# Local-attention phase: rebalanced Vector/GpSimd tile plan (products in groups of three, softmax charged as one block) and ring-slot indexing that allows odd tile counts per head

A Trainium2 kernel in raw Bass, reviewed for correctness before it was run.

## The reference

~~~python
import numpy as np
import jax
import jax.numpy as jnp
def _softmax(x, axis=-1):
    return jax.nn.softmax(x, axis=axis)
def _gelu(x):
    return jax.nn.gelu(x, approximate=True)
def _silu(x):
    return jax.nn.silu(x)
def _sigmoid(x):
    return jax.nn.sigmoid(x)
def _layernorm(x, axis=-1, eps=1e-05):
    m = jnp.mean(x, axis=axis, keepdims=True)
    v = jnp.var(x, axis=axis, keepdims=True)
    return (x - m) / jnp.sqrt(v + eps)
def _scatter_add(tgt, idx, src, axis=0):
    return tgt.at[idx].add(src)
def _segment_sum(src, seg, n):
    return jax.ops.segment_sum(src, seg, n)
kernel_name = 'mk_conv_preact_d2_conv_nchw256_r4_98800e'
def setup_inputs(seed: int=0):
    np.random.seed(seed)
    _w = jnp.asarray
    def _rec_inputs():
        import jax
        import jax.numpy as jnp
        _gk = jax.random.key(seed)
        x = -8.268e-05 + 0.9999 * jax.random.normal(jax.random.fold_in(_gk, 1), (16, 64, 56, 56), jnp.float32)
        return x
    x = _rec_inputs()
    def _L0_conv_setup():
        import jax, jax.numpy as jnp
        import numpy as np
        B, C, H, W = (16, 64, 56, 56)
        HEADS, DH, WS = (16, 16, 7)
        EPS = 1e-06
        key = jax.random.key(seed)
        k1, k2, k3 = jax.random.split(key, 3)
        return {'x': jax.random.normal(k1, (B, C, H, W), jnp.float32), 'bn_gamma': jnp.ones((C,), jnp.float32), 'bn_beta': jnp.zeros((C,), jnp.float32), 'bn_mean': jnp.zeros((C,), jnp.float32), 'bn_var': jnp.ones((C,), jnp.float32), 'qk_w': jax.random.normal(k2, (2 * C, C), jnp.float32) * 0.02, 'v_w': jax.random.normal(k3, (C, C), jnp.float32) * 0.02}
    _L0_conv_all = _L0_conv_setup()
    _L0_conv_in = {k: v for k, v in _L0_conv_all.items() if k in ('bn_gamma', 'bn_beta', 'bn_mean', 'bn_var', 'qk_w', 'v_w')}
    del _L0_conv_all
    def _L1_conv_setup():
        import jax, jax.numpy as jnp
        import numpy as np
        KSIZE = 5
        PAD = 2
        DILATE = 1
        STRIDE = 1
        NHEADS = 8
        def extract_patches(x, ksize=KSIZE, pad=PAD, dilate=DILATE, stride=STRIDE):
            N, D, H, W = x.shape
            xp = jnp.pad(x, ((0, 0), (0, 0), (pad, pad), (pad, pad)))
            Ho = (H + 2 * pad - dilate * (ksize - 1) - 1) // stride + 1
            Wo = (W + 2 * pad - dilate * (ksize - 1) - 1) // stride + 1
            slices = []
            for i in range(ksize):
                for j in range(ksize):
                    r0, c0 = (i * dilate, j * dilate)
                    slices.append(xp[:, :, r0:r0 + (Ho - 1) * stride + 1:stride, c0:c0 + (Wo - 1) * stride + 1:stride])
            return jnp.stack(slices, axis=2)
        key = jax.random.key(seed)
        k1, k2 = jax.random.split(key)
        N, D, H, W = (8, 64, 56, 56)
        outC = 64
        x = jax.random.normal(k1, (N, D, H, W), dtype=jnp.float32)
        w_out = jax.random.normal(k2, (outC, D), dtype=jnp.float32) * (1.0 / np.sqrt(D))
        b_out = jnp.zeros((outC,), dtype=jnp.float32)
        return {'x': x, 'w_out': w_out, 'b_out': b_out}
    _L1_conv_all = _L1_conv_setup()
    _L1_conv_in = {k: v for k, v in _L1_conv_all.items() if k in ('w_out', 'b_out')}
    del _L1_conv_all
    return {'x': x, 'L0_conv_bn_gamma': _L0_conv_in['bn_gamma'], 'L0_conv_bn_beta': _L0_conv_in['bn_beta'], 'L0_conv_bn_mean': _L0_conv_in['bn_mean'], 'L0_conv_bn_var': _L0_conv_in['bn_var'], 'L0_conv_qk_w': _L0_conv_in['qk_w'], 'L0_conv_v_w': _L0_conv_in['v_w'], 'L1_conv_w_out': _L1_conv_in['w_out'], 'L1_conv_b_out': _L1_conv_in['b_out']}
def reference(x, L0_conv_bn_gamma, L0_conv_bn_beta, L0_conv_bn_mean, L0_conv_bn_var, L0_conv_qk_w, L0_conv_v_w, L1_conv_w_out, L1_conv_b_out):
    import jax
    import jax.numpy as jnp
    def _L0_conv_ref(x, bn_gamma, bn_beta, bn_mean, bn_var, qk_w, v_w):
        import jax, jax.numpy as jnp
        import numpy as np
        B, C, H, W = (16, 64, 56, 56)
        HEADS, DH, WS = (16, 16, 7)
        EPS = 1e-06
        Bb, Cc, Hh, Ww = x.shape
        scale = DH ** (-0.5)
        inv = bn_gamma / jnp.sqrt(bn_var + EPS)
        xn = (x - bn_mean[:, None, None]) * inv[:, None, None] + bn_beta[:, None, None]
        n1, n2 = (Hh // WS, Ww // WS)
        t = xn.reshape(Bb, Cc, WS, n1, WS, n2).transpose(0, 3, 5, 2, 4, 1)
        tok = t.reshape(Bb * n1 * n2, WS * WS, Cc)
        qk = (tok @ qk_w.T).reshape(-1, WS * WS, 2, HEADS, DH)
        q = qk[:, :, 0].transpose(0, 2, 1, 3)
        k = qk[:, :, 1].transpose(0, 2, 1, 3)
        attn = jax.nn.softmax(jnp.einsum('bhqd,bhkd->bhqk', q, k) * scale, axis=-1)
        v = jax.nn.relu(tok @ v_w.T).reshape(-1, WS * WS, HEADS, DH).transpose(0, 2, 1, 3)
        o = jnp.einsum('bhqk,bhkd->bhqd', attn, v)
        o = o.transpose(0, 2, 1, 3).reshape(Bb, n1, n2, WS, WS, Cc)
        out = o.transpose(0, 5, 3, 1, 4, 2).reshape(Bb, Cc, Hh, Ww)
        return out
    def _L1_conv_ref(x, w_out, b_out):
        import jax, jax.numpy as jnp
        import numpy as np
        KSIZE = 5
        PAD = 2
        DILATE = 1
        STRIDE = 1
        NHEADS = 8
        def extract_patches(x, ksize=KSIZE, pad=PAD, dilate=DILATE, stride=STRIDE):
            N, D, H, W = x.shape
            xp = jnp.pad(x, ((0, 0), (0, 0), (pad, pad), (pad, pad)))
            Ho = (H + 2 * pad - dilate * (ksize - 1) - 1) // stride + 1
            Wo = (W + 2 * pad - dilate * (ksize - 1) - 1) // stride + 1
            slices = []
            for i in range(ksize):
                for j in range(ksize):
                    r0, c0 = (i * dilate, j * dilate)
                    slices.append(xp[:, :, r0:r0 + (Ho - 1) * stride + 1:stride, c0:c0 + (Wo - 1) * stride + 1:stride])
            return jnp.stack(slices, axis=2)
        N, D, H, W = x.shape
        K2 = KSIZE * KSIZE
        hdim = D // NHEADS
        patches = extract_patches(x)
        p = patches.reshape(N, NHEADS, hdim, K2, H, W)
        q = x.reshape(N, NHEADS, hdim, 1, H, W)
        scores = (p * q).sum(axis=2, keepdims=True)
        att = jax.nn.softmax(scores, axis=3)
        out = (p * att).sum(axis=3).reshape(N, D, H, W)
        out = jnp.einsum('ndhw,od->nohw', out, w_out) + b_out[None, :, None, None]
        return out
    def _gn(v, G=32, eps=1e-05):
        B_, C_, H_, W_ = v.shape
        g = v.reshape(B_, G, C_ // G, H_, W_)
        m = jnp.mean(g, axis=(2, 3, 4), keepdims=True)
        s = jnp.var(g, axis=(2, 3, 4), keepdims=True)
        return ((g - m) / jnp.sqrt(s + eps)).reshape(v.shape)
    def _ln_c(v, eps=1e-06):
        m = jnp.mean(v, axis=1, keepdims=True)
        s = jnp.var(v, axis=1, keepdims=True)
        return (v - m) / jnp.sqrt(s + eps)
    def _ln_t(v, eps=1e-05):
        m = jnp.mean(v, axis=-1, keepdims=True)
        s = jnp.var(v, axis=-1, keepdims=True)
        return (v - m) / jnp.sqrt(s + eps)
    def _to_tokens(v):
        B_, C_, H_, W_ = v.shape
        return v.reshape(B_, C_, H_ * W_).transpose(0, 2, 1)
    def _from_tokens(t, like):
        B_, C_, H_, W_ = like.shape
        return t.transpose(0, 2, 1).reshape(B_, C_, H_, W_)
    x = x + _L0_conv_ref(_gn(x), L0_conv_bn_gamma, L0_conv_bn_beta, L0_conv_bn_mean, L0_conv_bn_var, L0_conv_qk_w, L0_conv_v_w)
    x = x + _L1_conv_ref(_gn(x), L1_conv_w_out, L1_conv_b_out)
    return x
_drawn_inputs = setup_inputs
def setup_inputs(seed=0):
    import zlib
    import numpy as np
    out = dict(_drawn_inputs(seed))
    spreads = {'L0_conv_bn_gamma': (1.0, 0.6),
     'L0_conv_bn_beta': (0.0, 0.8),
     'L0_conv_bn_mean': (0.0, 0.8),
     'L0_conv_bn_var': (1.0, 0.6),
     'L1_conv_b_out': (0.0, 0.1)}
    factors = {'L0_conv_qk_w': 8.0, 'L0_conv_v_w': 3.025}
    for name, (base, spread) in spreads.items():
        noise = np.random.default_rng([zlib.crc32(name.encode()), seed]).standard_normal(out[name].shape)
        drawn = base * np.exp(spread * noise) if base else spread * noise
        out[name] = jnp.asarray(drawn.astype(out[name].dtype))
    for name, factor in factors.items():
        out[name] = (out[name] * factor).astype(out[name].dtype)
    return out
~~~

## The kernel before

This version passed the check below.

Parts that the change does not touch are left out, as marked.

~~~python
from contextlib import ExitStack
import concourse.bass as bass
from concourse import mybir
F32 = mybir.dt.float32
ALU = mybir.AluOpType
ACT = mybir.ActivationFunctionType
AX_X = mybir.AxisListType.X
P = 128
B, C, H, W = 16, 64, 56, 56
HW = H * W
BP = B // 2
BANK = 512
WS = 7
NI = H // WS
S = WS * WS
SP = 64
ELT = 4 * S
UT = 2 * ELT
HEADS_R = 8
UNITS = BP * NI
VW = 48
ATT_SCALE = 16 ** -0.5
BN_EPS = 1e-6
GN_EPS = 1e-5
KS = 5
R = 2
RG = 8
GR = H // RG
HR = GR + 2 * R
WP = W + 2 * R
HALO = HR * WP
RAW = HR * W
PIX = GR * W
LH = 8
HD = C // LH
NK = KS * KS
CH = HD // 2
TILE = CH * (GR + R) * (W + R)
HALF_PLANE = [(0, 0), (0, 1), (0, 2)] + [(dy, dx) for dy in (1, 2) for dx in range(-2, 3)]
ALL_SHIFTS = [(dy, dx) for dy in range(-2, 3) for dx in range(-2, 3)]
def slot_of(dy, dx):
    return (dy + R) * KS + dx + R
def region(dy, dx):
    rows = GR + dy
    c0 = min(R, R - dx)
    return R - dy, rows, c0, W + abs(dx)
def segments(rows, cols):
    if rows * cols <= BANK:
        return [(0, rows)]
    half = (rows + 1) // 2
    return [(0, half), (half, rows)]
DVE_SLOTS, POOL_SLOTS = 2, 2
S_TILES = len(HALF_PLANE)
MAX_PARTS, SUB_PARTS = 4, KS
RATES = {"dve": (1.04, 80.0), "pool": (2.15, 150.0)}
GROUP = 4
SCORES_FROM, SCORES_TO = 4e3, 90e3
def plan(scores, values):
    s = [("s", t, a) for t in range(S_TILES) for a in range(2)] if scores else []
    v = [list(range(NK)), list(range(NK))] if values else [[], []]
    at, order, n_s = {"dve": 0.0, "pool": 0.0}, [], len(s)
    softmax = 2 * MAX_PARTS + SUB_PARTS + 1 if scores else 0
    while s or v[0] or v[1]:
        who = "dve" if at["dve"] <= at["pool"] else "pool"
        rate, fixed = RATES[who]
        half = 0 if v[0] else 1
        due = (n_s - len(s)) * (SCORES_TO - SCORES_FROM) < n_s * (at[who] - SCORES_FROM)
        if s and (due or not v[half]):
            _, t, a = s.pop(0)
            _, rows, _, cols = region(*HALF_PLANE[t])
            cost = CH * rows * cols * rate + fixed
            if who == "dve":
                cost += CH * rows * cols * rate / 2 + fixed
            task = ("s", t, a, who == "dve")
        else:
            n = GROUP if who == "dve" else 1
            ks, v[half] = tuple(v[half][:n]), v[half][n:]
            cost = (2 * len(ks) - 1) * (CH * PIX * rate + fixed)
            task = ("v", half, ks)
        at[who] += cost
        order.append([at[who], who, task])
        if who == "dve" and not s and softmax:
            at["dve"] += 2.4e3
            softmax -= 1
    first_half = max([o[0] for o in order if o[2][:2] == ("v", 0)], default=0)
    latest = 0
    for o in sorted(order, key=lambda o: o[2][1:3] if o[2][0] == "s" else (99, o[2][1])):
        if o[2][0] == "s":
            o[0] = latest = max(latest, o[0])
        elif o[2][1] == 1:
            o[0] = max(o[0], first_half + 1)
    order.sort(key=lambda o: o[0])
    return [(who, task) for _, who, task in order]
FULL, ONLY_S, ONLY_V = plan(True, True), plan(True, False), plan(False, True)
def count(tiles, who):
    return sum(1 for w, _ in tiles if w == who)
def links(tiles):
    return sum((1 if t[0] == "s" else 2 * len(t[2]) - 2) for w, t in tiles if w == "dve")
assert count(FULL, "dve") % DVE_SLOTS == 0 and count(FULL, "pool") % POOL_SLOTS == 0
def before(j, number):
    if isinstance(j, int) and j == 0:
        return 0
    return (j - 1) * number(FULL) + number(ONLY_S)
def tiles_before(j, who):
    return before(j, lambda tiles: count(tiles, who))
def slot(j, n, who, slots):
    first = 0 if isinstance(j, int) and j == 0 else count(ONLY_S, who)
    return (first + n) % slots
def build(nc, x, bn_gamma, bn_beta, bn_mean, bn_var, qk_w, v_w, w_out, b_out, out):
    x1_flat = nc.dram_tensor("x1_dram", (1, 2 * C * BP * HW + 2 * R * W), F32).ap()
    x1_dram = x1_flat[0:1, R * W:R * W + 2 * C * BP * HW].rearrange("o (p bp n) -> p (o bp) n", p=2 * C, bp=BP)
    attn_dram = nc.dram_tensor("attn_dram", (2, C, BP, RG, PIX), F32).ap()
    x_rows = x.rearrange("(bp b2) c h w -> (b2 c) bp (h w)", b2=2)
    out_rows = out.rearrange("(bp b2) c h w -> (b2 c) bp (h w)", b2=2)
    attn_rows = attn_dram.rearrange("b2 c bp rg n -> (b2 c) bp (rg n)")
    with ExitStack() as ctx:
        def sem(name):
            return ctx.enter_context(nc.semaphore(name))
        consts = ctx.enter_context(nc.sbuf_tensor("consts", [P, 2400], F32))
        arena = ctx.enter_context(nc.sbuf_tensor("arena", [P, 50400], F32))
        PS = ctx.enter_context(nc.psum_tensor("PS", [P, 8, BANK], F32))
        used = [0, 0]
        def const(n):
            used[0] += n
            assert used[0] <= 2400
            return consts[:, used[0] - n:used[0]]
        def room(n):
            used[1] += n
            assert used[1] <= 50400, used[1]
            return arena[:, used[1] - n:used[1]]
        ident = const(P)
        pair_mean = const(P)
# ... lines 133 to 145 left out
        edge_ones = const(2 * 16)
        edge = const(2)
        pair_T = const(P)
        row_par = const(2 * C)
        no_rows = const(R * W)
        t_scale, t_bias, t_tmp = const(BP), const(BP), const(BP)
        xs = room(BP * HW).rearrange("p (b n) -> p b n", b=BP)
        tok = [room(UT) for _ in range(2)]
        qk_sb = [[room(UT + SP) for _ in range(2)] for _ in range(2)]
        v_ch = [room(2 * 4 * SP).rearrange("p (e r s) -> p e r s", e=2, r=4) for _ in range(2)]
        k_bd = [room(2 * HEADS_R * S).rearrange("p (r h s) -> p r h s", r=2, h=HEADS_R) for _ in range(4)]
        v_bd = [[room(16 * VW).rearrange("p (g n) -> p g n", n=VW) for _ in range(2)] for _ in range(2)]
        probs = [room(HEADS_R * SP).rearrange("p (h s) -> p h s", s=SP) for _ in range(4)]
        row_max = [room(HEADS_R) for _ in range(2)]
        probs_T = [room(4 * P).rearrange("p (j n) -> p j n", j=4) for _ in range(2)]
        rden = [room(HEADS_R) for _ in range(2)]
        o_tok = [room(2 * 2 * 2 * C).rearrange("p (e u b c) -> p e u b c", b=2, e=2, u=2) for _ in range(2)]
        res = [room(UT) for _ in range(2)]
        window_end = used[1]
        assert used[1] <= 50400
        used[1] = 0
        raw = [room(CH * RAW).rearrange("p (c n) -> p c n", c=CH) for _ in range(2)]
        xh = [room(HD * HALO).rearrange("p (c h w) -> p c h w", c=HD, h=HR) for _ in range(2)]
        sc = [room(NK * PIX).rearrange("p (k n) -> p k n", k=NK) for _ in range(2)]
        dve_ring = [room(TILE) for _ in range(DVE_SLOTS)]
        dve_extra = [room(CH * PIX) for _ in range(2)]
        pool_ring = [room(TILE) for _ in range(POOL_SLOTS)]
        smax = room(PIX)
        lsum = room(PIX)
        lden = [room(PIX) for _ in range(2)]
        o_loc = room(CH * PIX).rearrange("p (c n) -> p c n", c=CH)
        used[1] = 0
        x1_in = [room(HW) for _ in range(3)]
        at_in = [room(HW) for _ in range(3)]
        fin = [room(HW) for _ in range(2)]
        x_loaded = [sem(f"x_loaded{i}") for i in range(BP)]
        par_loaded = sem("par_loaded")
        w_zeroed = sem("w_zeroed")
        masks_ready = sem("masks_ready")
        bufs_zeroed = sem("bufs_zeroed")
        w_transposed = sem("w_transposed")
        wT_ready = sem("wT_ready")
        st = sem("st")
        gn_in = sem("gn_in")
        gn_out = sem("gn_out")
        sq_in = sem("sq_in")
        sq_out = sem("sq_out")
        affine_ready = sem("affine_ready")
        tok_ready = sem("tok_ready")
        proj_done = sem("proj_done")
        proj_copied = sem("proj_copied")
# ... lines 197 to 221 left out
        xh_ready = sem("xh_ready")
        dprod = sem("dprod")
        dprod_used = sem("dprod_used")
        pprod = sem("pprod")
        pprod_used = sem("pprod_used")
        dlink = sem("dlink")
        sc_copied = sem("sc_copied")
# ... lines 229 to 240 left out
        def unit_pixels(u):
            off = (u // NI) * HW + (u % NI) * W
            first = arena[:, off:off + 1] if isinstance(u, int) else arena[:, bass.ds(off, 1)]
            return bass.AP(first.tensor, first.offset, [list(first.ap[0]), [1, NI], [NI * W, WS], [NI, WS]])
        def of_pair(t, u):
            return t[:, u // NI:u // NI + 1] if isinstance(u, int) else t[:, bass.ds(u // NI, 1)]
        def residue(buf, e, r):
            return buf[:, e * ELT + r:e * ELT + r + 4 * (SP - 1) + 1:4]
        def units(eng, unit, peel=1):
            for u in range(peel):
# ... lines 251 to 256 left out
        def heads(eng, iteration, looped=LH - 2):
            iteration(0, 0, True, False, ONLY_S)
            iteration(1, 1, True, True, FULL)
            with eng.Fori(0, looped // 2) as i:
# ... lines 261 to 265 left out
        def multiply(eng, task, jp, buf):
            if task[0] == "s":
# ... lines 268 to 270 left out
                X = xh[jp][:, a * CH:(a + 1) * CH]
# ... lines 272 to 275 left out
            X = xh[1 - jp][:, half * CH:(half + 1) * CH]
# ... lines 277 to 285 left out
        def await_sums(eng, j, tiles, match):
            last = max(n for n, (_, t) in enumerate(tiles) if match(t))
            who = tiles[last][0]
            eng.wait_ge(dprod_used if who == "dve" else pprod_used,
                        tiles_before(j, who) + count(tiles[:last + 1], who))
        def await_pixels(eng, j, a):
            eng.wait_ge(xh_ready, 2 * j + a + 1)
        @block.sync
        def _(sp):
# ... lines 295 to 324 left out
            for j in range(2):
                for a in range(2):
                    if j:
                        sp.wait_ge(xh_ready, a + 1)
                    load_half(j, a)
            def iteration(j, jp, do_s, do_v, tiles):
                for a in range(2):
                    if do_v:
# ... lines 333 to 352 left out
        def _(pool):
# ... lines 354 to 361 left out
            nc.gpsimd.memset(head_mask, 1.0).then_inc(masks_ready, 1)
            pool.wait_ge(masks_ready, 1)
            nc.gpsimd.affine_select(out=ident, in_=ident, compare_op=ALU.not_equal, fill=1.0, base=0,
                                    pattern=[[-1, P]], channel_multiplier=1)
# ... lines 366 to 368 left out
            for n in range(2):
# ... lines 370 to 372 left out
                nc.gpsimd.affine_select(out=edge_ones[:, n * 16:(n + 1) * 16], in_=edge_ones[:, n * 16:(n + 1) * 16],
                                        compare_op=ALU.not_equal, fill=0.0, base=-(RG - 1) * n,
                                        pattern=[[-RG, 16]], channel_multiplier=1)
            slots = head_mask.rearrange("p (j h) -> p j h", h=2)
            nc.gpsimd.affine_select(out=slots, in_=slots, compare_op=ALU.is_ge, fill=0.0, base=0,
                                    pattern=[[-16, 4], [-64, 2]], channel_multiplier=1).then_inc(masks_ready, 1)
            pool.wait_ge(masks_ready, 2)
            for n in range(2):
                nc.gpsimd.affine_select(out=row_sel[:, n * C:(n + 1) * C], in_=row_sel[:, n * C:(n + 1) * C],
                                        compare_op=ALU.is_ge, fill=0.0, base=RG - 1 - RG * BP * n, pattern=[[-1, C]],
                                        channel_multiplier=RG)
            nc.gpsimd.affine_select(out=groups, in_=groups, compare_op=ALU.is_ge, fill=0.0, base=1,
                                    pattern=[[2, C], [0, 2]], channel_multiplier=-1)
            nc.gpsimd.affine_select(out=slots, in_=slots, compare_op=ALU.is_ge, fill=0.0, base=15,
                                    pattern=[[16, 4], [64, 2]], channel_multiplier=-1).then_inc(masks_ready, 1)
            pool.wait_ge(masks_ready, 3)
            for u in range(2):
                for b2 in range(2):
# ... lines 391 to 395 left out
            i.then_inc(bufs_zeroed, 1)
            pool.wait_ge(bufs_zeroed, 1)
            for u in range(2):
                for e in range(2):
# ... lines 400 to 409 left out
            def add_residual(u, up):
                pool.wait_ge(res_ready, 2 * u + 2)
                v = unit_pixels(u)
                nc.gpsimd.tensor_tensor(v, v, res[up].rearrange("p (i a c) -> p i a c", i=NI, a=WS),
                                        ALU.add).then_inc(added, 1)
            def unit(u, up, first, last):
                for k in range(4):
                    if k % 2 == 0:
                        pool.wait_ge(proj_copied, 3 * u + k // 2 + 1)
                    if not first:
                        pool.wait_ge(s_done, 4 * u + k - 3)
                    expand_keys(k, up)
                    if k == 1 and not (isinstance(u, int) and u < 2):
                        add_residual(u - 2, up)
            units(pool, unit, peel=2)
            add_residual(UNITS - 2, 0)
            add_residual(UNITS - 1, 1)
            pool.wait_ge(x1_stored, 16 * BP)
            for q in xh:
                nc.gpsimd.memset(q[:, :, :, 0:R], 0.0)
                i = nc.gpsimd.memset(q[:, :, :, R + W:WP], 0.0)
            i.then_inc(pads_zeroed, 1)
            pool.wait_ge(pads_zeroed, 1)
            def iteration(j, jp, do_s, do_v, tiles):
                n, done = 0, tiles_before(j, "pool")
                seen = set()
                if do_v:
                    pool.wait_ge(lexp_done, SUB_PARTS * j)
                for who, task in tiles:
                    if who != "pool":
                        continue
                    if task[0] == "s" and task[2] not in seen:
                        seen.add(task[2])
                        await_pixels(pool, j, task[2])
                    if not (isinstance(j, int) and j == 0 and n < POOL_SLOTS):
                        pool.wait_ge(pprod_used, done + n + 1 - POOL_SLOTS)
                    (o, a, b), = multiply(pool, task, jp, pool_ring[slot(j, n, "pool", POOL_SLOTS)])
                    nc.gpsimd.tensor_tensor(o, a, b, ALU.mult).then_inc(pprod, 1)
                    n += 1
            heads(pool, iteration)
        @block.scalar
        def _(act):
            act.wait_ge(wT_ready, 1)
            nc.scalar.activation(bn_inv, bn_off, ACT.Sqrt).then_inc(sq_out, 1)
            act.wait_ge(sq_in, 1)
            nc.scalar.activation(g_dev, g_std, ACT.Sqrt).then_inc(sq_out, 1)
            act.wait_ge(affine_ready, 1)
            act.wait_ge(bufs_zeroed, 2)
            def gather(u, up):
                nc.scalar.activation(tok[up].rearrange("p (i a c) -> p i a c", i=NI, a=WS), unit_pixels(u),
                                     ACT.Identity, bias=of_pair(t_bias, u), scale=of_pair(t_scale, u)
                                     ).then_inc(tok_ready, 1)
            def copy_qk(u, up, b2):
                act.wait_ge(proj_done, 3 * u + b2 + 1)
                nc.scalar.activation(qk_sb[up][b2][:, 0:UT], PS[:, 0, 0:UT], ACT.Copy).then_inc(proj_copied, 1)
            def copy_v(u, up):
                act.wait_ge(proj_done, 3 * u + 3)
                nc.scalar.activation(v_ch[up][:, :, :, 0:S], PS[:, 0, 0:UT].rearrange("p (e s r) -> p e r s", e=2, r=4),
                                     ACT.Relu).then_inc(proj_copied, 1)
            def place_values(u, up, e):
                act.wait_ge(vtr_done, 2 * u + e + 1)
# ... lines 471 to 475 left out
            def exponentials(n, k):
                act.wait_ge(sub_done, n + 1)
                nc.scalar.activation(probs[k][:, :, 0:S], probs[k][:, :, 0:S], ACT.Exp,
                                     scale=ATT_SCALE).then_inc(exp_done, 1)
            def copy_transposed(n, k, ready=True):
                act.wait_ge(pt_done, n + 1)
                if not (isinstance(n, int) and n < 2):
                    act.wait_ge(pv_done, n - 1)
                nc.scalar.activation(probs_T[k % 2].rearrange("p j n -> p (j n)"), PS[:, 4 + k % 2, :],
# ... lines 485 to 488 left out
            copy_v(0, 0)
            def unit(u, up, first, last):
                for k in range(4):
                    n = 4 * u + k
                    if not (first and k == 0):
                        copy_transposed(n - 1, (k - 1) % 4)
                    exponentials(n, k)
                    if k < 2:
                        place_values(u, up, k)
                    if not last:
                        if k == 0:
                            gather(u + 1, 1 - up)
                        elif k < 3:
                            copy_qk(u + 1, 1 - up, k - 1)
                        else:
                            copy_v(u + 1, 1 - up)
            units(act, unit)
# ... lines 506 to 509 left out
            def param(n, c):
                return row_par[:, n * C + c:n * C + c + 1] if isinstance(c, int) else \
                    row_par[:, bass.ds(n * C + c, 1)]
            def normalise_half(j, jp, a):
                act.wait_ge(raw_loaded[a], 32 * (j + 1))
                for c in range(CH):
                    chan = j * HD + a * CH + c
                    i = nc.scalar.activation(xh[jp][:, a * CH + c, :, R:R + W],
                                             raw[a][:, c, :].rearrange("p (h w) -> p h w", w=W),
                                             ACT.Identity, bias=param(1, chan), scale=param(0, chan))
                i.then_inc(scaled, 1)
                act.wait_ge(scaled, 2 * j + a + 1)
                for n, h in enumerate((0, R + GR)):
                    rows = xh[jp][:, a * CH:(a + 1) * CH, h:h + R, R:R + W]
                    i = nc.scalar.activation(rows, rows, ACT.Copy, scale=edge[:, n:n + 1])
                i.then_inc(xh_ready, 1)
            def copy_scores(j, jp, t, tiles):
                await_sums(act, j, tiles, lambda task: task[:2] == ("s", t))
                dy, dx = HALF_PLANE[t]
                r0, rows, c0, cols = region(dy, dx)
# ... lines 530 to 540 left out
                i.then_inc(sc_copied, 1)
            def iteration(j, jp, do_s, do_v, tiles):
                if not do_s:
                    return
# ... lines 545 to 548 left out
                else:
                    act.wait_ge(dprod, tiles_before(j, "dve"))
                    act.wait_ge(pprod, tiles_before(j, "pool"))
                for t in range(S_TILES):
                    copy_scores(j, jp, t, tiles)
                more = do_v and not (isinstance(j, int) and j + 1 >= LH)
                if more:
                    await_sums(act, j, tiles, lambda task: task[:2] == ("v", 0))
                    normalise_half(j + 1, 1 - jp, 0)
                for m in range(SUB_PARTS):
                    act.wait_ge(lsub_done, SUB_PARTS * j + m + 1)
                    v = sc[jp][:, m * KS:(m + 1) * KS, :].rearrange("p k n -> p (k n)")
                    nc.scalar.activation(v, v, ACT.Exp).then_inc(lexp_done, 1)
                if more:
                    await_sums(act, j, tiles, lambda task: task[:2] == ("v", 1))
                    normalise_half(j + 1, 1 - jp, 1)
            heads(act, iteration, LH - 4)
        @block.vector
        def _(dve):
# ... lines 568 to 633 left out
            def order_tokens(u, up):
# ... lines 635 to 637 left out
                for e in range(2):
                    src = PS[:, 7, e * 2 * P:(e + 1) * 2 * P].rearrange("p (h r s) -> p h r s", h=2, r=2)[:, :, :, 0:S]
                    dst = res[up][:, e * ELT:(e + 1) * ELT].rearrange("p (s r h) -> p h r s", r=2, h=2)
                    nc.vector.tensor_copy(dst, src).then_inc(res_ready, 1)
            def unit(u, up, first, last):
                for k in range(4):
                    n = 4 * u + k
                    subtract_max(n, k)
                    if not (first and k < 2):
                        normalise(n - 2, (k - 2) % 4, up if k >= 2 else 1 - up)
                    if k == 3 and not first:
                        order_tokens(u - 1, 1 - up)
                    if k == 3 and not (isinstance(u, int) and u < 3):
                        unit_stats(u - 3)
            def unit_stats(u):
                s = chunk_stats[:, 6 * u:6 * u + 6] if isinstance(u, int) else chunk_stats[:, bass.ds(6 * u, 6)]
                nc.vector.bn_stats(s, unit_pixels(u)).then_inc(x1_stats, 1)
            units(dve, unit, peel=3)
# ... lines 656 to 667 left out
            dve.wait_ge(pads_zeroed, 1)
            def norm_half(j, jp, a, tiles):
                await_sums(dve, j, tiles, lambda task: task[:2] == ("v", a))
                if not (isinstance(j, int) and j == 1 and a == 0):
                    dve.wait_ge(o_stored, 64 * (j - 1) + 32 * a)
                nc.vector.tensor_tensor(o_loc, PS[:, 4:8, 0:PIX],
                                        lden[1 - jp].unsqueeze(1).to_broadcast([P, CH, PIX]),
                                        ALU.mult).then_inc(out_norm, 1)
            def softmax_steps(j, jp):
                w = PIX // MAX_PARTS
                for m in range(MAX_PARTS):
                    def step_max(m=m):
                        if m == 0:
                            dve.wait_ge(sc_copied, S_TILES * (j + 1))
                        nc.vector.tensor_reduce(smax[:, m * w:(m + 1) * w],
                                                sc[jp][:, :, m * w:(m + 1) * w].rearrange("p k n -> p n k"),
                                                AX_X, ALU.max).then_inc(lmax_done, 1)
                    yield step_max
                for m in range(SUB_PARTS):
                    def step_sub(m=m):
                        if m == 0:
                            dve.wait_ge(lmax_done, MAX_PARTS * (j + 1))
                        v = sc[jp][:, m * KS:(m + 1) * KS, :]
                        nc.vector.tensor_tensor(v, v, smax.unsqueeze(1).to_broadcast([P, KS, PIX]),
                                                ALU.subtract).then_inc(lsub_done, 1)
                    yield step_sub
                for m in range(MAX_PARTS):
                    def step_sum(m=m):
                        if m == 0:
                            dve.wait_ge(lexp_done, SUB_PARTS * (j + 1))
                        nc.vector.tensor_reduce(lsum[:, m * w:(m + 1) * w],
                                                sc[jp][:, :, m * w:(m + 1) * w].rearrange("p k n -> p n k"),
                                                AX_X, ALU.add).then_inc(lsum_done, 1)
                    yield step_sum
                def step_inverse():
                    dve.wait_ge(lsum_done, MAX_PARTS * (j + 1))
                    nc.vector.reciprocal(lden[jp], lsum).then_inc(lden_done, 1)
                yield step_inverse
            def iteration(j, jp, do_s, do_v, tiles):
                n, done = 0, tiles_before(j, "dve")
                linked = before(j, links)
                seen = set()
                soft = list(softmax_steps(j, jp)) if do_s else []
                last_s = max([i for i, (_, t) in enumerate(tiles) if t[0] == "s"], default=0)
                last_v0 = max([i for i, (_, t) in enumerate(tiles) if t[0] == "v" and t[1] == 0], default=0)
                if do_v:
                    dve.wait_ge(lden_done, j)
                for i, (who, task) in enumerate(tiles):
                    if do_v and i == last_v0 + 3:
                        norm_half(j, jp, 0, tiles)
                    if do_s and i > last_s + 1 and soft:
                        soft.pop(0)()
                    if who != "dve":
                        continue
                    if task[0] == "s" and task[2] not in seen:
                        seen.add(task[2])
                        await_pixels(dve, j, task[2])
                    if not (isinstance(j, int) and j == 0 and n < DVE_SLOTS):
                        dve.wait_ge(dprod_used, done + n + 1 - DVE_SLOTS)
                    buf = dve_ring[slot(j, n, "dve", DVE_SLOTS)]
                    ops = multiply(dve, task, jp, buf)
                    if task[0] == "s":
                        _, rows, _, cols = region(*HALF_PLANE[task[1]])
                        w = CH // 2 * rows * cols
                        nc.vector.tensor_tensor(*ops[0], ALU.mult).then_inc(dlink, 1)
                        linked += 1
                        dve.wait_ge(dlink, linked)
                        nc.vector.tensor_tensor(buf[:, 0:w], buf[:, 0:w], buf[:, w:2 * w], ALU.add).then_inc(dprod, 1)
                    elif len(ops) == 1:
                        nc.vector.tensor_tensor(*ops[0], ALU.mult).then_inc(dprod, 1)
                    else:
                        total = buf[:, 0:CH * PIX]
                        nc.vector.tensor_tensor(*ops[0], ALU.mult).then_inc(dlink, 1)
                        dve.wait_ge(dprod, done + n)
                        nc.vector.tensor_tensor(*ops[1], ALU.mult).then_inc(dlink, 1)
                        linked += 2
                        summed = linked
                        for m in range(1, len(ops)):
                            if m + 1 < len(ops):
                                if m > 1:
                                    dve.wait_ge(dlink, summed)
                                nc.vector.tensor_tensor(*ops[m + 1], ALU.mult).then_inc(dlink, 1)
                                linked += 1
                            dve.wait_ge(dlink, summed)
                            i = nc.vector.tensor_tensor(total, total, dve_extra[m % 2], ALU.add)
                            if m + 1 < len(ops):
                                i.then_inc(dlink, 1)
                                linked += 1
                                summed = linked
                            else:
                                i.then_inc(dprod, 1)
                    n += 1
                for s in soft:
                    s()
                if do_v:
                    norm_half(j, jp, 1, tiles)
            heads(dve, iteration)
            for bp in range(BP):
# ... lines 766 to 776 left out
        def _(pe):
# ... lines 778 to 788 left out
            def project_qk(u, up, b2):
                if b2 == 0:
                    pe.wait_ge(tok_ready, u + 1)
                if not (isinstance(u, int) and u == 0 and b2 == 0):
                    pe.wait_ge(proj_copied, 3 * u + b2)
                nc.tensor.matmul(PS[:, 0, 0:UT], wqk_T[b2], tok[up], start=True, stop=True).then_inc(proj_done, 1)
# ... lines 795 to 797 left out
            def transpose_v(u, up, e):
                pe.wait_ge(proj_copied, 3 * u + 3)
                if not (isinstance(u, int) and u == 0 and e == 0):
                    pe.wait_ge(vbd_ready, 2 * u + e)
                for r in range(2):
                    i = nc.tensor.transpose(PS[:, 1, r * P:(r + 1) * P],
                                            v_ch[up][:, e, 2 * r:2 * r + 2, :].rearrange("p r s -> p (r s)"), ident)
                i.then_inc(vtr_done, 1)
            def scores(n, k, up):
                b2, e = k // 2, k % 2
                pe.wait_ge(kbd_ready, n + 1)
                if not (isinstance(n, int) and n < 2):
                    pe.wait_ge(sub_done, n - 1)
                for r in range(2):
# ... lines 812 to 814 left out
            def transpose_probs(n, k):
                pe.wait_ge(exp_done, n + 1)
                if not (isinstance(n, int) and n < 2):
                    pe.wait_ge(pt_copied, n - 1)
                for j in range(4):
# ... lines 820 to 822 left out
            def weigh_values(n, k, up, vbd):
                b2, e = k // 2, k % 2
                pe.wait_ge(pt_copied, n + 1)
                pe.wait_ge(vbd_ready, vbd)
                if not (isinstance(n, int) and n == 0):
                    pe.wait_ge(norm_done, n)
                for j in range(4):
# ... lines 830 to 833 left out
            def transpose_output(u, up):
                pe.wait_ge(norm_done, 4 * u + 4)
                if not (isinstance(u, int) and u == 0):
                    pe.wait_ge(res_ready, 2 * u)
                for e in range(2):
# ... lines 839 to 844 left out
            project_v(0, 0)
            def unit(u, up, first, last):
                for k in range(4):
                    n = 4 * u + k
                    scores(n, k, up)
                    if k < 2:
                        transpose_v(u, up, k)
                    if not (first and k == 0):
                        transpose_probs(n - 1, (k - 1) % 4)
                    if not (first and k < 2):
                        m = (k - 2) % 4
                        weigh_values(n - 2, m, up if k >= 2 else 1 - up,
                                     2 * u + m % 2 + 1 - (0 if k >= 2 else 2))
                    if not last:
                        if k in (1, 2):
                            project_qk(u + 1, 1 - up, k - 1)
                        elif k == 3:
                            project_v(u + 1, 1 - up)
                    if k == 3 and not first:
                        transpose_output(u - 1, 1 - up)
            units(pe, unit)
            transpose_probs(4 * UNITS - 1, 3)
            for k in (2, 3):
                weigh_values(4 * UNITS - 4 + k, k, 1, 2 * UNITS)
            transpose_output(UNITS - 1, 1)
            pair_means(1)
            pe.wait_ge(pair_ready, 1)
            nc.tensor.transpose(PS[0:2 * BP, 1, 0:P], g_pair, ident).then_inc(sel_done, 1)
            pe.wait_ge(pair_ready, 2)
            for n in range(2):
                for b2 in range(2):
                    i = nc.tensor.matmul(PS[b2 * C:(b2 + 1) * C, 2, n * C:(n + 1) * C], row_sel[0:2 * BP, n * C:(n + 1) * C],
                                         pair_T[0:2 * BP, b2 * C:(b2 + 1) * C], start=True, stop=True)
            i.then_inc(sel_done, 1)
            def iteration(j, jp, do_s, do_v, tiles):
                made = {"dve": tiles_before(j, "dve"), "pool": tiles_before(j, "pool")}
                n = {"dve": 0, "pool": 0}
                vs = [[t for _, t in tiles if t[0] == "v" and t[1] == a] for a in range(2)]
                for who, task in tiles:
                    ring, slots, ready, used_up = (dve_ring, DVE_SLOTS, dprod, dprod_used) if who == "dve" else \
                        (pool_ring, POOL_SLOTS, pprod, pprod_used)
                    buf = ring[slot(j, n[who], who, slots)]
                    n[who] += 1
                    pe.wait_ge(ready, made[who] + n[who])
                    if task[0] == "s":
                        _, t, a, folded = task
                        chans = CH // 2 if folded else CH
                        _, rows, _, cols = region(*HALF_PLANE[t])
                        if a == 0 and not (isinstance(j, int) and j == 0 and t < 2):
                            pe.wait_ge(sc_copied, S_TILES * j + t - 1)
                        for c in range(chans):
                            for s, (lo, hi) in enumerate(segments(rows, cols)):
                                i = nc.tensor.matmul(
                                    PS[:, 2 * (t % 2) + s, 0:(hi - lo) * cols], ident,
                                    buf[:, (c * rows + lo) * cols:(c * rows + hi) * cols],
                                    start=(a == 0 and c == 0), stop=(a == 1 and c == chans - 1))
                        i.then_inc(used_up, 1)
                    else:
                        _, half, ks = task
                        first, last = task == vs[half][0], task == vs[half][-1]
                        if first and not (isinstance(j, int) and j == 1 and half == 0):
                            pe.wait_ge(out_norm, 2 * (j - 1) + half)
                        for c in range(CH):
                            i = nc.tensor.matmul(PS[:, 4 + c, 0:PIX], ident, buf[:, c * PIX:(c + 1) * PIX],
                                                 start=first, stop=last)
                        i.then_inc(used_up, 1)
            heads(pe, iteration)
            for bp in range(BP):
# ... lines 913 to 920 left out
_INS = ["x", "L0_conv_bn_gamma", "L0_conv_bn_beta", "L0_conv_bn_mean", "L0_conv_bn_var", "L0_conv_qk_w",
        "L0_conv_v_w", "L1_conv_w_out", "L1_conv_b_out"]
def kernel(**inputs):
# ... lines 924 to 929 left out
    for name in _INS:
        a = _np.ascontiguousarray(inputs[name])
        arrays[f"in_{name}_dram"] = a
        args.append(nc.dram_tensor(f"in_{name}_dram", a.shape, _mybir.dt.from_np(a.dtype), kind="ExternalInput").ap())
    args.append(nc.dram_tensor("out_dram", (B, C, H, W), _mybir.dt.float32, kind="ExternalOutput").ap())
    build(nc, *args)
    r = _run(nc, [arrays], core_ids=[0])
    return r.results[0]["out_dram"]
~~~

## The change

The change retunes the static plan that divides the second layer's score and value products between the Vector engine and GpSimd. The softmax is now charged to the Vector engine as one 38 µs block once the scores are finished, so GpSimd takes most of the value tiles during that time. Value products are folded three at a time, and the scores are spread up to 100 µs. Because a head may now own an odd number of tiles per engine, the two-slot rings choose their slot from the head's parity rather than relying on an even count.

~~~diff
--- before.py
+++ after.py
@@ -48,19 +48,20 @@
     if rows * cols <= BANK:
         return [(0, rows)]
     half = (rows + 1) // 2
     return [(0, half), (half, rows)]
-DVE_SLOTS, POOL_SLOTS = 2, 2
+SLOTS = 2
 S_TILES = len(HALF_PLANE)
 MAX_PARTS, SUB_PARTS = 4, KS
 RATES = {"dve": (1.04, 80.0), "pool": (2.15, 150.0)}
-GROUP = 4
-SCORES_FROM, SCORES_TO = 4e3, 90e3
+SOFTMAX = 38e3
+GROUP = 3
+SCORES_FROM, SCORES_TO = 4e3, 100e3
 def plan(scores, values):
     s = [("s", t, a) for t in range(S_TILES) for a in range(2)] if scores else []
     v = [list(range(NK)), list(range(NK))] if values else [[], []]
     at, order, n_s = {"dve": 0.0, "pool": 0.0}, [], len(s)
-    softmax = 2 * MAX_PARTS + SUB_PARTS + 1 if scores else 0
+    softmax = SOFTMAX if scores else 0.0
     while s or v[0] or v[1]:
         who = "dve" if at["dve"] <= at["pool"] else "pool"
         rate, fixed = RATES[who]
         half = 0 if v[0] else 1
@@ -78,11 +79,11 @@
             cost = (2 * len(ks) - 1) * (CH * PIX * rate + fixed)
             task = ("v", half, ks)
         at[who] += cost
         order.append([at[who], who, task])
-        if who == "dve" and not s and softmax:
-            at["dve"] += 2.4e3
-            softmax -= 1
+        if not s:
+            at["dve"] += softmax
+            softmax = 0.0
     first_half = max([o[0] for o in order if o[2][:2] == ("v", 0)], default=0)
     latest = 0
     for o in sorted(order, key=lambda o: o[2][1:3] if o[2][0] == "s" else (99, o[2][1])):
         if o[2][0] == "s":
@@ -95,18 +96,17 @@
 def count(tiles, who):
     return sum(1 for w, _ in tiles if w == who)
 def links(tiles):
     return sum((1 if t[0] == "s" else 2 * len(t[2]) - 2) for w, t in tiles if w == "dve")
-assert count(FULL, "dve") % DVE_SLOTS == 0 and count(FULL, "pool") % POOL_SLOTS == 0
 def before(j, number):
     if isinstance(j, int) and j == 0:
         return 0
     return (j - 1) * number(FULL) + number(ONLY_S)
 def tiles_before(j, who):
     return before(j, lambda tiles: count(tiles, who))
-def slot(j, n, who, slots):
-    first = 0 if isinstance(j, int) and j == 0 else count(ONLY_S, who)
-    return (first + n) % slots
+def slot(jp, j, n, who):
+    first = 0 if isinstance(j, int) and j == 0 else count(ONLY_S, who) + (1 - jp) * count(FULL, who)
+    return (first + n) % SLOTS
 def build(nc, x, bn_gamma, bn_beta, bn_mean, bn_var, qk_w, v_w, w_out, b_out, out):
     x1_flat = nc.dram_tensor("x1_dram", (1, 2 * C * BP * HW + 2 * R * W), F32).ap()
     x1_dram = x1_flat[0:1, R * W:R * W + 2 * C * BP * HW].rearrange("o (p bp n) -> p (o bp) n", p=2 * C, bp=BP)
     attn_dram = nc.dram_tensor("attn_dram", (2, C, BP, RG, PIX), F32).ap()
@@ -166,11 +166,11 @@
         used[1] = 0
         raw = [room(CH * RAW).rearrange("p (c n) -> p c n", c=CH) for _ in range(2)]
         xh = [room(HD * HALO).rearrange("p (c h w) -> p c h w", c=HD, h=HR) for _ in range(2)]
         sc = [room(NK * PIX).rearrange("p (k n) -> p k n", k=NK) for _ in range(2)]
-        dve_ring = [room(TILE) for _ in range(DVE_SLOTS)]
+        dve_ring = [room(TILE) for _ in range(SLOTS)]
         dve_extra = [room(CH * PIX) for _ in range(2)]
-        pool_ring = [room(TILE) for _ in range(POOL_SLOTS)]
+        pool_ring = [room(TILE) for _ in range(SLOTS)]
         smax = room(PIX)
         lsum = room(PIX)
         lden = [room(PIX) for _ in range(2)]
         o_loc = room(CH * PIX).rearrange("p (c n) -> p c n", c=CH)
@@ -440,11 +440,11 @@
                         continue
                     if task[0] == "s" and task[2] not in seen:
                         seen.add(task[2])
                         await_pixels(pool, j, task[2])
-                    if not (isinstance(j, int) and j == 0 and n < POOL_SLOTS):
-                        pool.wait_ge(pprod_used, done + n + 1 - POOL_SLOTS)
-                    (o, a, b), = multiply(pool, task, jp, pool_ring[slot(j, n, "pool", POOL_SLOTS)])
+                    if not (isinstance(j, int) and j == 0 and n < SLOTS):
+                        pool.wait_ge(pprod_used, done + n + 1 - SLOTS)
+                    (o, a, b), = multiply(pool, task, jp, pool_ring[slot(jp, j, n, "pool")])
                     nc.gpsimd.tensor_tensor(o, a, b, ALU.mult).then_inc(pprod, 1)
                     n += 1
             heads(pool, iteration)
         @block.scalar
@@ -721,11 +721,11 @@
                         continue
                     if task[0] == "s" and task[2] not in seen:
                         seen.add(task[2])
                         await_pixels(dve, j, task[2])
-                    if not (isinstance(j, int) and j == 0 and n < DVE_SLOTS):
-                        dve.wait_ge(dprod_used, done + n + 1 - DVE_SLOTS)
-                    buf = dve_ring[slot(j, n, "dve", DVE_SLOTS)]
+                    if not (isinstance(j, int) and j == 0 and n < SLOTS):
+                        dve.wait_ge(dprod_used, done + n + 1 - SLOTS)
+                    buf = dve_ring[slot(jp, j, n, "dve")]
                     ops = multiply(dve, task, jp, buf)
                     if task[0] == "s":
                         _, rows, _, cols = region(*HALF_PLANE[task[1]])
                         w = CH // 2 * rows * cols
@@ -880,11 +880,11 @@
                 made = {"dve": tiles_before(j, "dve"), "pool": tiles_before(j, "pool")}
                 n = {"dve": 0, "pool": 0}
                 vs = [[t for _, t in tiles if t[0] == "v" and t[1] == a] for a in range(2)]
                 for who, task in tiles:
-                    ring, slots, ready, used_up = (dve_ring, DVE_SLOTS, dprod, dprod_used) if who == "dve" else \
-                        (pool_ring, POOL_SLOTS, pprod, pprod_used)
-                    buf = ring[slot(j, n[who], who, slots)]
+                    ring, ready, used_up = (dve_ring, dprod, dprod_used) if who == "dve" else \
+                        (pool_ring, pprod, pprod_used)
+                    buf = ring[slot(jp, j, n[who], who)]
                     n[who] += 1
                     pe.wait_ge(ready, made[who] + n[who])
                     if task[0] == "s":
                         _, t, a, folded = task
~~~

## The check

The check is the build for the chip, then a run in the instruction-level simulator with its race detector on. The run must end, and the outputs must be finite and agree with the reference within bounds. The ways it can end:

A. it passes
B. a data race: two accesses to the same memory (SBUF, PSUM or DRAM) that nothing orders, a PSUM bank conflict among them
C. a semaphore race: a wait that different increments can meet, or an increment or clear that is not ordered with a wait and can change what the wait sees
D. deadlock or hang: instructions wait on each other for ever, whether the build finds the cycle, the simulator stops, or the run times out
E. NaN or inf turns up in an output or on the way
F. wrong values: finite, but they differ from the reference by more than the check allows
G. a read of memory that was never written or still holds another tile's data, or an access out of bounds
H. the build refuses the kernel: no space, an operand or instruction that the hardware rules do not allow, or a check of the builder such as low-precision accumulation
I. the chip stops the program with an error

## The review, before the run

**Plan worked out.** `CH*PIX` is 1568, so a Vector value group of three costs 8553.6 and a GpSimd value tile 3521.2. Stepping `plan(True, True)` gives 60 tiles, 21 on Vector and 39 on GpSimd. Both counts are odd, so the deleted assert would have failed and the new `slot` carries real weight. Zero-based, the last half-0 value tile is index 31 (GpSimd), the first half-1 tile is 33 (Vector), and the last score tile is 45 (Vector). Indices 46–58 are GpSimd half-1 tiles and 59 is a Vector group. `ONLY_S` is unchanged.

**Ring slots.** The true slot is `(tiles_before(j) + n) % 2`, with `tiles_before = (j-1)*FULL + ONLY_S`.
- For odd j (jp=1), `(j-1)*FULL` is even, and the formula adds 0.
- For even j (jp=0), it has the parity of `FULL`, and the formula adds `count(FULL, who)`.
- Head 8 (`ONLY_V`, jp=0) has seven `FULL` passes before it, the same parity.
- All three callers pass `(jp, j, n, who)`. Producers wait for `done + n + 1 - SLOTS`, exactly the previous user of that slot. The loop body must unroll both parities, because `xh[jp]` is a Python list.

**Vector fold with three operands.** The `dlink` increments are op0, op1, op2 and the first add: 4, equal to `2*len-2`.
- The first add waits for L+2, and the second for L+4, which covers op2 and the first add.
- `dve_extra` is reused only after `dve.wait_ge(dprod, done + n)`.
- The single remaining shift in `ONLY_V` takes the `len(ops) == 1` branch, with 0 links.

**Deadlock through the softmax (the least trusted place).** `step_sum` waits for `lexp_done`. ScalarE's exponentials come after `await_sums(... ("v", 0))` and `normalise_half(j + 1, ...)`. If Vector reached `step_sum` with half-0 tiles still to produce, it would hang. Steps are popped from index 47, so the first sum step falls at 56, while half 0 ends at 31. Only Vector tile 59 remains, and it is half 1, which the exponentials do not need. Step 0 needs all 13 score copies, and every Vector score tile is at or before 45.

**Deadlock through `out_norm`.** TensorE stops at tile 33 until `norm_half(j, jp, 0)`, which Vector runs at i = 34.
- Before that, Vector produces only tile 33, whose slot was last used by tile 28.
- `norm_half` waits for tile 31, which TensorE reaches without tile 33.
- In `ONLY_V`, half 0 ends with a Vector tile at 42768. GpSimd half-1 tiles planned earlier are pushed to `first_half + 1`, so `last_v0 + 3` is a GpSimd tile and Vector does not block first.

**PSUM.** Scores use banks 0–3 and values 4–7.
- Score tiles are forced into (t, a) order by `latest`. The t9 tie at 79165.4 keeps append order because the sort is stable.
- Within a head, TensorE waits for the `sc_copied` of t−2 before reusing a bank pair.
- A new value half starts only after `out_norm`.

**Shared SBUF.**
- `sc[jp]` is normalised while value tiles read `sc[1-jp]`. ScalarE waits for all earlier `dprod` and `pprod` before rewriting it.
- `xh[1-jp]` halves are overwritten only after the sums of the half that reads them.
- Max, subtract, exponential, sum and reciprocal are chained by `lmax_done`, `lsub_done`, `lexp_done` and `lsum_done`, even now that they run back to back.
- `o_loc` is guarded by `o_stored`; `lden` alternates.

**Space, operands, numerics.** Arena sizes are unchanged. Every shown use of the old slot constants is replaced. Sums associate in threes instead of fours, which is negligible in fp32.

**Residual doubt.** The sync iteration and the body of `multiply` are not shown. Both passed before, and nothing in the plan adds a dependency on them.

A 0.90, B 0.02, C 0.01, D 0.04, E 0.005, F 0.01, G 0.005, H 0.005, I 0.005

Forecast: A

## The result

The version passed the check.

## Why

The one run shown is this version, and it passed. No run with a part left out is shown, so the reasons below come from counting the code; each slip described is not run.

**Odd tile counts in the two-slot rings.** With `GROUP = 3` and the new softmax charge, `plan(True, True)` gives Vector 13 score tiles and 8 value groups, 21 in all. GpSimd gets 13 score tiles and 26 single value tiles, 39 in all. Both are odd, so the assert in the earlier version would have refused this plan.

The new `slot` adds `(1 - jp) * count(FULL, who)`. From head 1 on, the true position of a tile is `(j - 1) * FULL + ONLY_S + n`. For odd j the factor `j - 1` is even and adds nothing modulo 2. For even j it adds the parity of `FULL`, and jp is then 0. Slots therefore keep alternating across heads.

That matters on GpSimd, where `pool.wait_ge(pprod_used, done + n + 1 - SLOTS)` guarantees only that the tile two back has been consumed. Without the new term, the first GpSimd tile of head 2 would take slot `count(ONLY_S, "pool") % 2`. GpSimd's last tile of head 1 (n = 38) sits in that same slot, and neither this wait nor the one on `lexp_done` covers it. The write could then race with TensorE's read. On Vector the same slip would be hidden at this boundary, because `norm_half(j, jp, 1, tiles)` at the end of head 1 already waits until TensorE has consumed tile 59, Vector's last.

**Softmax steps against ScalarE.** `step_sum` waits for `lexp_done`. In heads 1 to 6, where `more` holds, ScalarE issues the exponentials only after `await_sums(act, j, tiles, lambda task: task[:2] == ("v", 0))`.
- Counting `FULL` from zero, half 0 ends at tile 31 and the scores at tile 45.
- Steps are popped from 47, so the four maxima and five subtractions take 47–55 and the sums start at 56.
- Vector's only tile left is 59, which belongs to half 1. ScalarE waits for half 1 only after the exponentials.

A plan that left Vector a half-0 tile behind the first sum would hang. Vector's sum step would stand ahead of that tile, and the exponentials would wait for it.

**`out_norm`.** TensorE holds at tile 33, the first of half 1, until `norm_half(j, jp, 0, tiles)`, which Vector reaches at i = 34. The only tile Vector makes between the end of half 0 and that call is 33. Its slot was last used by Vector's tile 28, which TensorE reads earlier. `norm_half` needs tile 31, also earlier in TensorE's order. In `ONLY_V` the two early GpSimd half-1 tiles are pushed to `first_half + 1`, so they follow the last half-0 tile.

**Groups of three.** A group increments `dlink` four times: op0, op1, op2 and the first add. `links` counts `2 * 3 - 2 = 4`. The second add waits for `summed`, which is then the fourth increment, so both its operands are complete. Had `links` disagreed with the emitted increments, the `dlink` targets from the next head on would be off, since `linked` restarts from `before(j, links)` at each head.

**Score order.** The loop that sets `latest` forces (t, a) order. Tile (9, 1), planned on Vector at 78476.64, is raised to 79165.4 to tie with (9, 0), and the stable sort keeps (9, 0) first. TensorE's `start=(a == 0 and c == 0)` depends on that order.

**Not settled.** The pass does not show that the new plan is faster. It does not show which of these orderings was ever close to failing. The bodies of `multiply` and of the sync engine's iteration are left out; the change does not touch them, and they passed before.

## On a chip

The pass says nothing about whether the planned balance holds in time. By the Trainium skill's page on SBUF, a Vector instruction with two SBUF inputs contends with a GpSimd instruction that reads SBUF, and the second to issue blocks fully, while `RATES` gives each engine one fixed rate. The ordering rests on semaphores in the code rather than on those rates, but no chip run is shown.

## The review in hindsight

The forecast was right. The deciding step was working the plan out to real indices instead of arguing from its shape: 21 and 39 tiles, half 0 ending at 31, the scores at 45, sums from 56, and Vector left with only tile 59. That closed both the ring question and the softmax deadlock from lines on the page.

The parity argument for `slot` was carried through odd heads, even heads and the last head, and it was tied to the deleted assert. It did not spell out that a wrong term could bite at a head boundary on GpSimd, while the last `norm_half` of a head covers Vector there. Inside a head all three callers share the formula, and the wait on the tile two back is exact. That is an omission in explanation, not an error.

The doubt was kept to the lines left out, which the change does not touch.

## What to carry to other kernels

When a change to a static plan can make per-trip tile counts odd, check that the ring slot and the semaphore target still name the same earlier tile across a trip boundary, for both parities of the trip. When work is moved within such a plan, list the new order with indices. For each blocking step on an engine, confirm that the engine owes nothing, later in its own program, that the step's producer is waiting for. Recount link increments whenever a group size changes.
